# A change to a kernel

A Trainium2 kernel in raw Bass for eight cores. Each change is traced through the code before it is run; then its result is given, and at the end why.

## The inputs

From the reference program:

~~~python
kernel_name = 'mk_perceiver_d1_seqx_r4_063c63'
~~~

The reference program's inputs, by name, type and shape, before any split over the cores:

~~~text
x: float32 [4, 256, 256]
ctx_1024: float32 [4, 4096, 256]
mask_BxS2_bf0: bool [4, 4096]
L0_xattn_Wq: float32 [256, 256]
L0_xattn_bq: float32 [256]
L0_xattn_Wkv: float32 [256, 512]
L0_xattn_bkv: float32 [512]
L0_xattn_Wout: float32 [256, 256]
L0_xattn_bout: float32 [256]
L0_attn_Wq: float32 [256, 256]
L0_attn_Wk: float32 [256, 256]
L0_attn_Wv: float32 [256, 256]
L0_attn_Wo: float32 [256, 256]
L0_attn_W_gamma: float32 [16]
L0_attn_b_gamma: float32 [16]
L0_attn_W_lambda: float32 [16]
L0_attn_b_lambda: float32 [16]
L0_ffn_gate_w: float32 [8, 256]
L0_ffn_wg: float32 [8, 128, 256]
L0_ffn_wu: float32 [8, 128, 256]
L0_ffn_wd: float32 [8, 256, 128]
L0_ffn_sg: float32 [128, 256]
L0_ffn_su: float32 [128, 256]
L0_ffn_sd: float32 [256, 128]
~~~

## The kernel

This version passes the check below. Parts that the changes do not touch are left out, as marked.

~~~python
from contextlib import ExitStack
import numpy as np
import concourse.bass as bass
import concourse.mybir as mybir
F32 = mybir.dt.float32
F32R = mybir.dt.float32r
BF16 = mybir.dt.bfloat16
U8 = mybir.dt.uint8
ALU = mybir.AluOpType
ACT = mybir.ActivationFunctionType
AX = mybir.AxisListType
CORES = 8
P = 128
B, T, D = 4, 256, 256
S = 4096
H, HD = 16, 16
NC = D // P
NQ = T // P
OWN = 1
CH = 512
NCH = S // CH
KT = S // P
HP = P // HD
PAIRS = H // 2
HALF = S // 2
STEPS_PAIR = 16
STEPS = PAIRS * STEPS_PAIR
BLOCKS = 2 * NQ * NCH
ROW = 64
AUX = 3
USED = AUX + 3 * HD
K_PARTS = (0, 0, 1)
SLOTS = 6
PROBS = 4
RAW = 2
PARTS = 4
LAG = 2
LOWS = 4
SCALE = HD ** -0.5
LN_EPS = 1e-5
NORM_EPS2 = 1e-24
E, F = 8, 128
GROUPS = E // 2
HPB = 4
KS = D + H
SPLIT_PASSES = [(w, t, c) for c in range(NC) for w, t in ((0, 0), (0, 1), (1, 0))]
FIRST_PIECES = [(0, 0, 2), (1, 0, 2), (0, 2, 4), (1, 2, 4), (0, 4, 6), (0, 6, 7), (0, 7, 8), (1, 4, 6), (1, 6, 8)]
CB = 2 * NQ
WOVEN = {(3, 0): 2, (3, 1): 2, (4, 0): 2, (4, 1): 2, (5, 0): 2, (5, 1): 2, (6, 0): 2, (6, 1): 3, (7, 0): 3, (7, 1): 2}
TRAIL = {(6, 0): 2, (6, 1): 2, (7, 0): 2, (7, 1): 0}
PRE_UNITS = sum(WOVEN.values()) + sum(TRAIL.values())
LOOP = (
# ... lines 53 to 61 left out
DRAINED = ("centre0", "centre1", "centre2", "turn_on", "wout")
# ... lines 63 to 85 left out
UNITS, ORDER = make_units()
LAST_UNIT = {p: max(n for n, u in enumerate(UNITS) if u[0] != "turn" and u[0] // BLOCKS <= p < (u[0] + u[1]) / BLOCKS) for p in range(PAIRS)}
LAST_BLOCKS = LAST_UNIT[PAIRS - 1]
TURN_UNIT = {u[1]: n for n, u in enumerate(UNITS) if u[0] == "turn"}
PIECE_START = {p * BLOCKS + CB * c0: f"piece{p}_{c0}" for p, c0, _ in FIRST_PIECES}
DRAIN_TURNS = [n for n in range(LAST_BLOCKS + 1, len(UNITS))]
WARM = {"first": 26, "acc": 3, "x1": 2, "x1T": 2, "gates": 9, "scan": 1, "mix": 4, "ln3": 7, "copy": 3}
def build(nc, x, ctxT_in, mask, carry_in, Wq, Wk, Wv, Wout, wlast_in, cols_in, rows_all, AqT, AkT, AvT, AoT, gateT, guT, downT, out):
    with ExitStack() as top:
        sems = {}
        def sem(name):
            if name not in sems:
                sems[name] = top.enter_context(nc.semaphore(name))
            return sems[name]
        def sb(name, shape, dt=F32, scope=top):
            return scope.enter_context(nc.sbuf_tensor(name, shape, dt))
        ps = top.enter_context(nc.psum_tensor("ps", [P, 8, 512], F32))
# ... lines 103 to 114 left out
        zerob = sb("zerob", [P, P], BF16)
        scratch = ExitStack()
        q_high = [sb(f"q_high{i}", [P, T], F32R, scope=scratch) for i in range(2)]
        scratch.close()
        o_un = sb("o_un", [P, 512])[:, 0:(H - 2) * NQ * (HD + 1)].rearrange("p (h q c) -> p h q c", h=H - 2, q=NQ)
        carry = sb("carry", [H, 1])
# ... lines 121 to 123 left out
        scrap = sb("scrap", [P, 1])
        scratch = ExitStack()
        sxn = sb("sxn", [P, NQ, D], scope=scratch)
        scratch.close()
        wout_sb = sb("wout_sb", [P, NC, D])
        scratch = ExitStack()
        q_cut = [sb(f"q_cut{i}", [P, T], scope=scratch) for i in range(2)]
        scratch.close()
        accS = sb("accS", [P, T])
        mean_of = sb("mean_of", [P, P])
        sb("behind_q_cut", [P, P])
        region = ExitStack()
        ctx_high = [sb(f"ctx_high{i}", [P, NC, CH], F32R, scope=region) for i in range(PARTS)]
        ctx_low = [sb(f"ctx_low{i}", [P, NC, CH], F32R, scope=region) for i in range(PARTS)]
        region.close()
        late = ExitStack()
        third = [sb(f"kslot{4 + i}", [P, HALF], F32R, scope=late) for i in range(2)]
        aqT = sb("aqT", [P, NC, D], scope=late)
        akx = sb("akx", [P, NC, KS], scope=late)
        avT = sb("avT", [P, NC, D], scope=late)
        aoT = sb("aoT", [P, NC, D], scope=late)
        starts = sb("starts", [P, HPB, P], scope=late)
        block_mask = sb("block_mask", [P, HP, HD], scope=late)
        spread = sb("spread", [H, H, HD], scope=late)
        wlast = sb("wlast", [P, 2, D + 2], scope=late)
        late.close()
        sb("region", [P, 2 * PARTS * NC * CH])
        keys = ExitStack()
        kp0 = sb("kp0", [P, 2, S], F32R, scope=keys)
        keys.close()
        last = ExitStack()
        gu = sb("gu", [P, NC, GROUPS * 512 + 256], scope=last)
        wd = sb("wd", [P, E + 1, D], scope=last)
        ao_pad = sb("ao_pad", [P, HPB, D], scope=last)
        gT = sb("gT", [P, NC, E], scope=last)
        lower = sb("lower", [P, E, E], scope=last)
        zeros = sb("zeros", [H, P], scope=last)
        last.close()
        sb("keys", [P, 2 * S])
        loop = ExitStack()
        scratch = ExitStack()
        wk = [sb(f"wk_{n}", [P, NC, D], F32R, scope=scratch) for n in ("high", "low")]
        wv = [sb(f"wv_{n}", [P, NC, D], F32R, scope=scratch) for n in ("high", "low")]
        scratch.close()
        late_p = [sb(f"pT{i}", [P, 4, T], scope=loop) for i in range(2, PROBS)]
        mask_u8 = sb("mask_u8", [KT, P], U8, scope=loop)
        mrow = sb("mrow", [KT, P], scope=loop)
        kslot0 = sb("kslot0", [P, HALF], F32R, scope=loop)
        scratch = ExitStack()
        wk_sb = sb("wk_sb", [P, NC, D], scope=scratch)
        wv_sb = sb("wv_sb", [P, NC, D], scope=scratch)
        wq_sb = sb("wq_sb", [P, NC, D], scope=scratch)
        sxnT = sb("sxnT", [P, NC, T], scope=scratch)
        scratch.close()
        kslot1 = sb("kslot1", [P, HALF], F32R, scope=loop)
        kslot2 = sb("kslot2", [P, HALF], F32R, scope=loop)
        scratch = ExitStack()
        wqx = sb("wqx", [P, NC, PAIRS * P], scope=scratch)
        scratch.close()
        kslot3 = sb("kslot3", [P, HALF], F32R, scope=loop)
        kslot = [kslot0, kslot1, kslot2, kslot3, *third]
        qall = sb("qall", [P, PAIRS, T], F32R, scope=loop)
        pm = sb("pm", [P, PAIRS * BLOCKS], scope=loop)
        nm = sb("nm", [P, 2, 2 * NQ], scope=loop)
        mt = sb("mt", [P, 2, NQ, P], scope=loop)
        raw = ExitStack()
        ctx_raw = [sb(f"ctx_raw{i}", [P, NC, CH], scope=raw) for i in range(RAW)]
        raw.close()
        pT = [sb(f"pT{i}", [P, 4, T], scope=loop) for i in range(2)] + late_p
        keys = ExitStack()
        kp1 = sb("kp1", [P, 2, S], F32R, scope=keys)
        keys.close()
        ahead_of = ExitStack()
        on = sb("on", [P, NQ, D], scope=ahead_of)
        onT = sb("onT", [P, NC, T], scope=ahead_of)
        rden = sb("rden", [P, NQ, H - 2], scope=ahead_of)
        ahead_of.close()
        sb("keys1", [P, 2 * S], scope=loop)
        kp = [kp0, kp1]
        vall = sb("vall", [P, H, KT, HD + 1], scope=loop)
        loop.close()
        rec = ExitStack()
        rlast = sb("rlast", [P, NQ, 2], scope=rec)
        x1T = sb("x1T", [P, NC, T], scope=rec)
        k_sb = sb("k_sb", [P, NQ, D], scope=rec)
        ksq = sb("ksq", [P, NQ, D], scope=rec)
        kk = sb("kk", [P, NQ, D], scope=rec)
        v_front = sb("v_front", [P, D], scope=rec)
        vT = sb("vT", [P, NC, P], scope=rec)
        qT = sb("qT", [P, NC, P], scope=rec)
        q_half = [sb(f"q_half{i}", [P, NC, P], scope=rec) for i in range(2)]
        qF = sb("qF", [P, NC, P], scope=rec)
        sm = {n: sb("sm_" + n, [P, NQ * H], scope=rec) for n in ("ss", "rn", "t", "rr", "den", "rho", "kscale")}
        gate_in = sb("gate_in", [P, 2, NQ, H], scope=rec)
        gate_ex = sb("gate_ex", [P, 2, NQ, H], scope=rec)
        floor2 = sb("floor2", [P, NQ], scope=rec)
        rho_own = sb("rho_own", [P, H], scope=rec)
        rhoT = sb("rhoT", [H, NQ, P], scope=rec)
        to_end = sb("to_end", [H, P], scope=rec)
        since = sb("since", [H, P], scope=rec)
        aff = [sb(f"aff{i}", [P, HPB, P], scope=rec) for i in range(3)]
        dec = [sb(f"dec{i}", [P, HPB, P], scope=rec) for i in range(4)]
        state = sb("state", [P, NC, P], scope=rec)
        yT = sb("yT", [P, HPB, P], scope=rec)
        yfT = sb("yfT", [P, NC, P], scope=rec)
        xn3 = sb("xn3", [P, D], scope=rec)
        xn3T = sb("xn3T", [P, NC, P], scope=rec)
        lg = sb("lg", [P, E], scope=rec)
        pr = sb("pr", [P, E], scope=rec)
        mx1 = sb("mx1", [P, 1], scope=rec)
        sum1 = sb("sum1", [P, 1], scope=rec)
        ahead = sb("ahead", [P, E, E], scope=rec)
        tie = sb("tie", [P, E, E], scope=rec)
        rank = sb("rank", [P, E], scope=rec)
        cw = sb("cw", [P, E], scope=rec)
        silu = sb("silu", [P, E + 1, F], scope=rec)
        h_sb = sb("h_sb", [P, E + 1, F], scope=rec)
        hT = sb("hT", [P, E + 1, P], scope=rec)
        out_sb = sb("out_sb", [P, D], scope=rec)
        rec.close()
        block = top.enter_context(nc.Block())
        NCK = 2 * NCH
        FILL = 16 * 2 * len(K_PARTS)
        LATE = (8 + HPB) * 16
        def key_bank(c):
            return 4 if c == 1 else 2
        def unit_bank(n):
            if n < PRE_UNITS:
                return 6 if n % 2 else 4
            return 6 if UNITS[n][0] == "turn" or UNITS[n][1] == 1 and n != LAST_BLOCKS else 4
        def score_bank(s):
            return 2 - 2 * (s % 2)
        def read_ahead(n):
            return max(m for m in range(n) if unit_bank(m) == unit_bank(n)) + 1
        def half_slot(pair, half):
            return (2 * pair + half) % SLOTS
        def low_done(c):
            return (sem("ctx_low_first"), c + 1) if c < LOWS else (sem("ctx_low_rest"), c - LOWS + 1)
        @block.sync
        def _(sp):
            def load_chunk(c):
                if c >= RAW:
                    sp.wait_ge(*low_done(c - RAW))
                sp.dma_start(ctx_raw[c % RAW][:, :, :], ctxT_in[c]).then_inc(sem(f"ctx_loaded{c % RAW}"), 16)
            def key_rows(pair, dst, dst_lo, lo, hi, done):
                g, p0 = divmod(2 * pair, HP)
                for a in range(2):
                    for r, part in enumerate(K_PARTS):
                        row = ROW * a + AUX + HD * r
                        sp.dma_start(dst[row:row + HD, dst_lo:dst_lo + hi - lo].bitcast(F32),
                                     kp[g][p0 + a:P:HP, part, lo:hi].bitcast(F32)).then_inc(done, 16)
            def piece(pair, c0, c1):
                sp.wait_ge(sem("k_low"), NC * c1 - 1)
                key_rows(pair, kslot[half_slot(pair, c0 // 4)], c0 * CH % HALF, c0 * CH, c1 * CH, sem(f"piece{pair}_{c0}"))
            def fill(pair, half):
                i = half_slot(pair, half)
                key_rows(pair, kslot[i], 0, half * HALF, (half + 1) * HALF, sem(f"slot_filled{i}"))
            def mask_rows(half):
                sp.wait_ge(sem("slot_ones"), 2 * half + 2)
                for a in range(2):
                    sp.dma_start(kslot[half][ROW * a:ROW * a + 1, :].bitcast(F32).rearrange("o (c k) -> o c k", k=P),
                                 mrow[half * KT // 2:(half + 1) * KT // 2, :]).then_inc(sem(f"aux_rows{half}"), 16)
            def copy_aux(half, i):
                sp.wait_ge(sem(f"aux_rows{half}"), 32)
                for a in range(2):
                    sp.dma_start(kslot[i][ROW * a:ROW * a + AUX, :].bitcast(F32),
                                 kslot[half][ROW * a:ROW * a + AUX, :].bitcast(F32)).then_inc(sem(f"aux_rows{i}"), 16)
# ... lines 291 to 324 left out
            sp.wait_ge(sem("v_evacuated"), NCK)
            for dst, src in ((aqT, AqT), (akx, AkT), (avT, AvT), (aoT, AoT)):
                sp.dma_start(dst[:, :, 0:D], src.rearrange("(c p) n -> p c n", p=P)).then_inc(sem("late_loaded"), 16)
            sp.dma_start(wlast[:, :, :], wlast_in).then_inc(sem("late_loaded"), 16)
            for pair in range(3, PAIRS):
                for half in range(2):
                    sp.wait_ge(sem("s2_done"), STEPS_PAIR * (pair - 3) + STEPS_PAIR // 2 * (half + 1))
                    fill(pair, half)
                if pair == 4:
                    for i in range(2):
                        sp.wait_ge(sem(f"slot_filled{half_slot(2, i)}"), FILL)
                        sp.wait_ge(sem(f"slot_filled{half_slot(3, i)}"), FILL)
                    for q, c0, _ in FIRST_PIECES:
                        sp.wait_ge(sem(f"piece{q}_{c0}"), FILL)
                    sp.dma_start(gT[:, :, :], gateT.rearrange("(c p) n -> p c n", p=P)).then_inc(sem("late_loaded"), 16)
                    sp.dma_start(gu[:, :, :], guT.rearrange("(c p) n -> p c n", p=P)).then_inc(sem("late_loaded"), 16)
                    sp.dma_start(wd[:, :, :], downT.rearrange("e f d -> f e d")).then_inc(sem("late_loaded"), 16)
                    sp.wait_ge(sem("ao_padded"), 1)
                    for hh in range(HPB):
                        sp.dma_start(ao_pad[32 * hh:32 * hh + HD, :, :],
                                     AoT.rearrange("(b a r e) o -> b r e a o", a=4, r=2, e=HD)[hh // 2, hh % 2]).then_inc(sem("late_loaded"), 16)
            sp.wait_ge(sem("late_loaded"), LATE)
            sp.wait_ge(sem("out_ready"), 1)
            sp.dma_start(out, out_sb[:, :]).then_inc(sem("out_stored"), 16)
            sp.wait_ge(sem("out_stored"), 16)
        @block.gpsimd
        def _(pool):
            pool.memset(identb[:, :], 0.0).then_inc(sem("pool_const"), 1)
            pool.memset(ident[:, :], 0.0).then_inc(sem("pool_const"), 1)
            pool.memset(mhalf[:, :], -0.5).then_inc(sem("pool_const"), 1)
            pool.memset(mt[:, :, :, :], 0.0).then_inc(sem("pool_const"), 1)
# ... lines 356 to 361 left out
            def slot_ones(half):
                for a in range(2):
                    pool.memset(kslot[half][ROW * a:ROW * a + AUX, :].bitcast(F32), 1.0).then_inc(sem("slot_ones"), 1)
                    pool.wait_ge(sem("slot_ones"), 2 * half + a + 1)
            pool.wait_ge(sem("mt_ones"), 1)
            slot_ones(0)
            def inverse_root(name, n):
                pool.wait_ge(sem(name + "_var"), 1)
                pool.tensor_tensor(rstd[:, 0:n], veps[:, 0:n], mhalf[:, 0:n], ALU.pow).then_inc(sem(name + "_root"), 1)
            def split_low(c):
                pool.wait_ge(sem("ctx_highs"), c + 1)
                if c >= PARTS:
                    pool.wait_ge(sem("v_proj"), 2 * (c - PARTS + 1))
                pool.tensor_tensor(ctx_low[c % PARTS][:, :, :], ctx_raw[c % RAW][:, :, :], ctx_high[c % PARTS][:, :, :].bitcast(F32),
                                   ALU.subtract).then_inc(sem("ctx_low_rest"), 1)
            def query_cut(pair):
                pool.wait_ge(sem("q_high"), pair + 1)
                if pair >= 2:
                    pool.wait_ge(sem("q_done"), pair - 1)
                pool.tensor_scalar(q_cut[pair % 2][:, :], q_high[pair % 2][:, :].bitcast(F32), low_col, 1.0, ALU.mult,
                                   ALU.mult).then_inc(sem("q_cut"), 1)
# ... lines 383 to 388 left out
            pool.wait_ge(sem("wv_high"), 1)
            pool.tensor_tensor(wv[1][:, :, :], wv_sb[:, :, :], wv[0][:, :, :].bitcast(F32), ALU.subtract).then_inc(sem("wv_low"), 1)
            pool.memset(vall[:, :, :, HD], 1.0).then_inc(sem("v_ones"), 1)
            pool.wait_ge(sem("cols_loaded"), 16)
# ... lines 393 to 400 left out
            def split_max(pair):
# ... lines 402 to 411 left out
                pool.wait_ge(part, 2 * pair + 1)
                pool.tensor_tensor(lows, own, highs, ALU.subtract).then_inc(part, 1)
            def constants():
                made = sem("made")
                for m, v in ((spread, 0.0), (starts, 0.0), (block_mask, 1.0)):
                    pool.memset(m[:, :, :], v).then_inc(made, 1)
                pool.memset(mean_of[:, :], 1.0 / D).then_inc(made, 1)
                pool.wait_ge(made, 4)
                pool.affine_select(out=spread[:, :, :], in_=spread[:, :, :], compare_op=ALU.not_equal, fill=1.0, base=0,
                                   pattern=[[-1, H], [0, HD]], channel_multiplier=1).then_inc(made, 1)
                pool.affine_select(out=starts[:, :, :], in_=starts[:, :, :], compare_op=ALU.not_equal, fill=1.0, base=0,
                                   pattern=[[0, HPB], [-1, P]], channel_multiplier=1).then_inc(made, 1)
                pool.affine_select(out=block_mask[:, :, :], in_=block_mask[:, :, :], compare_op=ALU.is_ge, fill=0.0, base=0,
                                   pattern=[[-HD, HP], [0, HD]], channel_multiplier=1).then_inc(made, 1)
                pool.wait_ge(made, 7)
                pool.affine_select(out=block_mask[:, :, :], in_=block_mask[:, :, :], compare_op=ALU.is_ge, fill=0.0, base=HD - 1,
                                   pattern=[[HD, HP], [0, HD]], channel_multiplier=-1).then_inc(sem("consts"), 1)
                pool.wait_ge(sem("bc_loaded"), 32)
                for i, by in ((0, -1.0 / HD), (1, -1.0), (2, 1.0 / HD)):
                    pool.tensor_scalar(gl_bc[:, i, :], gl_bc[:, i, :], by, 1.0, ALU.mult, ALU.mult).then_inc(sem("gates_scaled"), 1)
            def last_constants():
                for i in range(2):
                    pool.wait_ge(sem(f"slot_filled{half_slot(2, i)}"), FILL)
                    pool.wait_ge(sem(f"slot_filled{half_slot(3, i)}"), FILL)
                for q, c0, _ in FIRST_PIECES:
                    pool.wait_ge(sem(f"piece{q}_{c0}"), FILL)
                pool.memset(zeros[:, :], 0.0).then_inc(sem("last_made"), 1)
                pool.memset(lower[:, :, :], 1.0).then_inc(sem("last_made"), 1)
                pool.wait_ge(sem("last_made"), 2)
                pool.affine_select(out=lower[:, :, :], in_=lower[:, :, :], compare_op=ALU.is_gt, fill=0.0, base=0,
                                   pattern=[[1, E], [-1, E]], channel_multiplier=0).then_inc(sem("consts"), 1)
                pool.wait_ge(sem("consts"), 2)
                pool.memset(ao_pad[:, :, :], 0.0).then_inc(sem("ao_padded"), 1)
            for pair in range(PAIRS):
                split_max(pair)
                if pair == 1:
                    pool.wait_ge(sem("v_evacuated"), NCK)
                    constants()
                if pair == 3:
                    last_constants()
            inverse_root("ln2", NQ)
            tok_heads = lambda t, q: t[:, q, :].rearrange("p (h e) -> p h e", h=H)
            def scale_keys(q):
                return pool.tensor_tensor(tok_heads(kk, q), tok_heads(k_sb, q),
                                          sm["kscale"][:, q * H:(q + 1) * H].unsqueeze(2).broadcast_to([P, H, HD]), ALU.mult)
            def weight(hg):
                pool.wait_ge(sem("affinity_copied"), hg + 1)
                pool.wait_ge(sem("scan_done"), hg + 1)
                pool.tensor_tensor(dec[hg][:, :, :], dec[hg][:, :, :], aff[hg][:, :, :], ALU.mult).then_inc(sem("weighted_first"), 1)
            pool.wait_ge(sem("kscale"), 1)
            pool.wait_ge(sem("rk_ready"), NQ)
            scale_keys(OWN).then_inc(sem("kk_ready"), 1)
            weight(0)
            weight(1)
            pool.wait_ge(sem("kscale"), 2)
            scale_keys(0).then_inc(sem("kk_ready"), 1)
# ... lines 468 to 470 left out
        def _(pe):
            def transpose(dst, src, idt, **k):
                return pe.matmul(dst, src, idt, start=True, stop=True, is_transpose=True, **k)
            def turn_tiles(name, bank, src):
                for c in range(NC):
                    for t in range(NQ):
                        m = transpose(ps[:, bank, (c * NQ + t) * P:(c * NQ + t + 1) * P], src[:, t, c * P:(c + 1) * P], ident[:, :])
                m.then_inc(sem(name), 1)
            def keep_zero(n, bank):
                for _ in range(n):
                    m = pe.matmul(ps[:, bank, :], zerob[:, :], identb[:, :].unsqueeze(1).broadcast_to([P, 4, P]), start=True, stop=True)
                return m
            def keep_warm(n, bank):
                for _ in range(n):
                    pe.matmul(ps[:, bank, :], identb[:, :], identb[:, :].unsqueeze(1).broadcast_to([P, 4, P]), start=True, stop=True)
            def project_keys(c, g):
                if g == 0:
                    pe.wait_ge(*low_done(c))
                if c >= 2:
                    pe.wait_ge(sem("k_low"), (1 if c == 2 else 2 * c - 1) + g)
                for n, (wi, ti, dc) in enumerate(SPLIT_PASSES):
                    part = (ctx_high, ctx_low)[ti][c % PARTS]
                    m = pe.matmul(ps[:, key_bank(c) + g, :], wk[wi][:, dc, g * P:(g + 1) * P], part[:, dc, :],
                                  start=n == 0, stop=n == len(SPLIT_PASSES) - 1)
                m.then_inc(sem("k_proj"), 1)
            def project_values(c, half):
                if c == 0:
                    pe.wait_ge(sem("wv_low"), 1)
                else:
                    pe.wait_ge(sem("v_evacuated"), 2 * c - 1 + half)
                for j in range(2):
                    t = 2 * half + j
                    for n, (wi, ti, dc) in enumerate(SPLIT_PASSES):
                        part = (ctx_high, ctx_low)[ti][c % PARTS]
                        m = pe.matmul(ps[:, half, j * D:(j + 1) * D], part[:, dc, t * P:(t + 1) * P], wv[wi][:, dc, :],
                                      start=n == 0, stop=n == len(SPLIT_PASSES) - 1)
                m.then_inc(sem("v_proj"), 1)
            def project_queries(pair):
                if pair >= 2:
                    pe.wait_ge(sem("q_done"), pair - 1)
                for c in range(NC):
                    m = pe.matmul(ps[:, 6 + pair % 2, 0:T], wqx[:, c, pair * P:(pair + 1) * P], sxnT[:, c, :],
                                  start=c == 0, stop=c == NC - 1)
                m.then_inc(sem("q_proj"), 1)
            def max_block(g, bank):
                pair, b = divmod(g, BLOCKS)
                kc, qt, a = b // 4, b // 2 % 2, b % 2
                rows = slice(ROW * a, ROW * a + USED)
                return pe.matmul(ps[:, bank, :], qall[rows, pair, qt * P:(qt + 1) * P],
                                 kslot[half_slot(pair, kc // 4)][rows, kc % 4 * CH:(kc % 4 + 1) * CH], start=True, stop=True)
            def unit(n):
# ... lines 522 to 530 left out
                for g in range(g0, g0 + blocks):
                    pair, b = divmod(g, BLOCKS)
                    if g in PIECE_START:
                        pe.wait_ge(sem(PIECE_START[g]), FILL)
                        pe.wait_ge(sem(f"aux_rows{half_slot(pair, b // 16)}"), 32)
                    elif pair >= 2 and b % 16 == 0:
                        i = half_slot(pair, b // 16)
                        pe.wait_ge(sem(f"slot_filled{i}"), FILL * ((pair - 2) // 3 + 1))
                        pe.wait_ge(sem(f"aux_rows{i}"), 32)
                    m = max_block(g, bank + g - g0)
                m.then_inc(sem("unit_filled"), 1)
            def turn_acc(pair, bank):
                pe.wait_ge(sem("acc_copied"), pair + 1)
                for qt in range(NQ):
                    m = transpose(ps[:, bank, qt * P:(qt + 1) * P], accS[:, qt * P:(qt + 1) * P], ident[:, :])
                m.then_inc(sem("unit_filled"), 1)
            def turn_max(pair):
                pe.wait_ge(sem("mt_parts"), 2 * pair + 2)
                if pair:
                    pe.wait_ge(sem("exp_done"), STEPS_PAIR * pair - 1)
                else:
                    pe.wait_ge(sem("k_low"), NCK)
                for qt in range(NQ):
                    m = transpose(ps[:, score_bank(STEPS_PAIR * pair), qt * P:(qt + 1) * P], mt[:, pair % 2, qt, :], ident[:, :])
                m.then_inc(sem("mt_turned"), 1)
# ... lines 556 to 571 left out
            def weigh(s):
                pair, u = divmod(s, STEPS_PAIR)
                pe.wait_ge(sem("exp_done"), s + 1)
                if s == 0:
                    pe.wait_ge(sem("acc_zero"), 1)
                    pe.wait_ge(sem("v_ones"), 1)
                if u == 0 and pair:
                    pe.wait_ge(sem("acc_copied"), pair)
                for i in range(4):
                    m = pe.matmul(ps[32 * i:32 * i + HD + 1, 7, 0:T], vall[:, 2 * pair + i // 2, 2 * u + i % 2, :],
                                  pT[s % PROBS][:, i, :], start=u == 0, stop=u == STEPS_PAIR - 1, tile_position=(0, 32 * i))
                m.then_inc(sem("pv_done"), 1)
            def centre(i):
                pe.wait_ge(sem("late_loaded"), LATE)
                pe.wait_ge(sem("consts"), 1)
                pe.wait_ge(sem("unit_read"), LAST_BLOCKS + 1)
                if i:
                    pe.wait_ge(sem("centred"), i)
                w = (aqT, akx, avT)[i]
                for c in range(NC):
                    m = pe.matmul(ps[:, 4, 0:D], mean_of[:, :], w[:, c, 0:D], start=c == 0, stop=c == NC - 1)
                m.then_inc(sem("drained"), 1)
# ... lines 594 to 670 left out
            for t in range(NQ):
                pe.wait_ge(sem("xT_ready"), t + 1)
                if t == 0:
                    pe.wait_ge(sem("keys_summed"), 1)
# ... lines 675 to 686 left out
            def head_of(hg, hh):
                return HP * (hh // 2) + 2 * hg + hh % 2
            def decay_rows(hg):
                if hg >= 2:
                    pe.wait_ge(sem("scan_done"), hg - 1)
                for hh in range(HPB):
                    h = head_of(hg, hh)
                    m = transpose(ps[:, 6 + hg % 2, hh * P:(hh + 1) * P], rho_own[:, h:h + 1].broadcast_to([P, P]), ident[:, :])
                m.then_inc(sem("decay_rows"), 1)
# ... lines 696 to 722 left out
            def mix(hg):
                if hg < 3:
                    pe.wait_ge(sem("weighted_first"), hg + 1)
                else:
                    pe.wait_ge(sem("weighted_rest"), 1)
                if hg:
                    pe.wait_ge(sem("yT_ready"), hg)
                for hh in range(HPB):
                    h = head_of(hg, hh)
                    m = pe.matmul(ps[32 * hh:32 * hh + HD, 5, hg * P:(hg + 1) * P], kk[:, OWN, h * HD:(h + 1) * HD], dec[hg][:, hh, :],
                                  start=True, stop=True, tile_position=(0, 32 * hh))
                m.then_inc(sem("mixed"), 1)
            def y_part(hg):
                pe.wait_ge(sem("yT_ready"), hg + 1)
                if hg == 0:
                    pe.wait_ge(sem("scan_done"), 4)
                return pe.matmul(ps[:, 7, 0:D], yT[:, hg, :], ao_pad[:, hg, :], start=hg == 0, stop=hg == 3)
            pe.wait_ge(sem("kk_ready"), 1)
            pe.wait_ge(sem("mix_zero"), 1)
# ... lines 742 to 755 left out
            mix(2)
            y_part(0)
            y_part(1)
            mix(3)
            pe.wait_ge(sem("yf_ready"), 1)
            for g in range(NC):
                pe.matmul(ps[:, 7, 0:D], yfT[:, g, :], aoT[:, g, :], start=False, stop=False)
            y_part(2)
            y_part(3).then_inc(sem("y_proj"), 1)
            keep_warm(WARM["ln3"], 6)
            pe.wait_ge(sem("ln3_centred"), 1)
            for c in range(NC):
                m = transpose(ps[:, 3, c * P:(c + 1) * P], xn3[:, c * P:(c + 1) * P], ident[:, :])
            m.then_inc(sem("x_turned"), 1)
            keep_warm(WARM["copy"], 6)
            pe.wait_ge(sem("xT_ready"), NQ + 1)
            for c in range(NC):
                m = pe.matmul(ps[:, 7, 0:E], xn3T[:, c, :], gT[:, c, :], start=c == 0, stop=c == NC - 1)
            m.then_inc(sem("logits"), 1)
            def gate_up(i):
                width = 256 if i == GROUPS else 512
                for c in range(NC):
                    m = pe.matmul(ps[:, i, 0:width], xn3T[:, c, :], gu[:, c, i * 512:i * 512 + width],
                                  start=c == 0, stop=c == NC - 1)
                m.then_inc(sem("gu_done"), 1)
            def turn_hidden(i):
                bank = (5, 6, 0, 1, 2)[i]
                experts = (E,) if i == GROUPS else (2 * i, 2 * i + 1)
                pe.wait_ge(sem("h_ready"), experts[-1] + 1)
                for n, e in enumerate(experts):
                    m = transpose(ps[:, bank, n * P:(n + 1) * P], h_sb[:, e, :], ident[:, :])
                m.then_inc(sem("h_turned"), 1)
            def down(i):
                pe.wait_ge(sem("hT_ready"), i + 1)
                if i == 0:
                    pe.wait_ge(sem("logits_read"), 1)
                for e in ((E,) if i == GROUPS else (2 * i, 2 * i + 1)):
                    m = pe.matmul(ps[:, 7, 0:D], hT[:, e, :], wd[:, e, :], start=e == 0, stop=e == E)
                return m
            gate_up(0)
            gate_up(1)
            gate_up(2)
            gate_up(3)
            turn_hidden(0)
            gate_up(GROUPS)
            turn_hidden(1)
            down(0)
            turn_hidden(2)
            down(1)
            turn_hidden(3)
            down(2)
            turn_hidden(GROUPS)
            down(3)
            down(GROUPS).then_inc(sem("down_done"), 1)
        @block.scalar
        def _(act):
            def copy(dst, src):
                return act.activation(dst, src, ACT.Copy)
            act.dma_start(cols[:, :], cols_in).then_inc(sem("cols_loaded"), 16)
            act.dma_start(wq_sb[:, :, :], Wq).then_inc(sem("wq_loaded"), 16)
            def split_high(c):
                act.wait_ge(sem(f"ctx_loaded{c % RAW}"), 16 * (c // RAW + 1))
                if c >= PARTS:
                    act.wait_ge(sem("v_proj"), 2 * (c - PARTS + 1))
                copy(ctx_high[c % PARTS][:, :, :], ctx_raw[c % RAW][:, :, :]).then_inc(sem("ctx_highs"), 1)
            def key_high(c, g):
                act.wait_ge(sem("k_proj"), 2 * c + g + 1)
                act.activation(kp[g][:, 0, c * CH:(c + 1) * CH], ps[:, key_bank(c) + g, :], ACT.Identity,
                               bias=bk_col[:, g:g + 1]).then_inc(sem("k_high"), 1)
            def values(c, half):
                act.wait_ge(sem("v_proj"), 2 * c + half + 1)
                kt = 4 * c + 2 * half
                copy(vall[:, :, kt:kt + 2, 0:HD].rearrange("p h k e -> p k h e"),
                     ps[:, half, :].rearrange("p (k h e) -> p k h e", k=2, h=H)).then_inc(sem("v_evacuated"), 1)
            def query_high(pair):
                act.wait_ge(sem("q_proj"), pair + 1)
                if pair >= 2:
                    act.wait_ge(sem("q_cut"), pair - 1)
                act.activation(q_high[pair % 2][:, :], ps[:, 6 + pair % 2, 0:T], ACT.Identity,
                               bias=bq_col[:, pair:pair + 1]).then_inc(sem("q_high"), 1)
            act.wait_ge(sem("wk_loaded"), 16)
            copy(wk[0][:, :, :], wk_sb[:, :, :]).then_inc(sem("wk_high"), 1)
            split_high(0)
            split_high(1)
            act.wait_ge(sem("wv_loaded"), 16)
            copy(wv[0][:, :, :], wv_sb[:, :, :]).then_inc(sem("wv_high"), 1)
            act.wait_ge(sem("cols_loaded"), 16)
            key_high(0, 0)
# ... lines 844 to 847 left out
            act.wait_ge(sem("ln1_turned"), 1)
            copy(sxnT[:, :, :], ps[:, 7, :].rearrange("p (c t) -> p c t", c=NC)).then_inc(sem("ln1T_ready"), 1)
            query_high(0)
            split_high(3)
# ... lines 852 to 869 left out
            def qrow(pair):
                act.wait_ge(sem("mt_turned"), pair + 1)
                for a in range(2):
                    copy(qall[ROW * a:ROW * a + AUX, pair, :],
                         ps[ROW * a:ROW * a + AUX, score_bank(STEPS_PAIR * pair), 0:T]).then_inc(sem("qrow_ready"), 1)
            for c in range(NCH - LAG, NCH):
# ... lines 876 to 879 left out
            for s in range(STEPS + 2):
                pair, u = divmod(s, STEPS_PAIR)
                if s < STEPS:
# ... lines 883 to 885 left out
                    act.activation(pT[s % PROBS][:, :, :], ps[:, score_bank(s):score_bank(s) + 2, :].rearrange(
                        "p a (j t) -> p (a j) t", j=2), ACT.Exp, scale=SCALE).then_inc(sem("exp_done"), 1)
                if u == 1 and pair >= 1:
                    act.wait_ge(sem("pv_done"), s - 1)
                    if pair >= 2:
                        act.wait_ge(sem("unit_filled"), TURN_UNIT[pair - 2] + 1)
                    copy(accS[:, :], ps[:, 7, 0:T]).then_inc(sem("acc_copied"), 1)
                if u == STEPS_PAIR - 1 and pair + 1 < PAIRS:
                    qrow(pair + 1)
            act.activation(scrap[:, :], ident[:, 0:1], ACT.Sqrt)
            for t in range(NQ):
                act.wait_ge(sem("x_turned"), t + 1)
                copy(x1T[:, :, t * P:(t + 1) * P], ps[:, 5 - t, 0:NC * P].rearrange("p (c t) -> p c t", c=NC)).then_inc(sem("xT_ready"), 1)
            for t in range(NQ):
                act.wait_ge(sem("rk_proj"), t + 1)
                act.activation(ksq[:, t, :], ps[:, 6 + t, 0:D], ACT.Square).then_inc(sem("rk_squared"), 1)
            for t in range(NQ):
                copy(k_sb[:, t, :], ps[:, 6 + t, 0:D]).then_inc(sem("rk_ready"), 1)
            act.wait_ge(sem("kn_var"), 1)
            act.activation(sm["t"][:, :], sm["ss"][:, :], ACT.Sqrt).then_inc(sem("kn_sqrt"), 1)
            act.activation(scrap[:, :], ident[:, 0:1], ACT.Exp)
            def queries(i):
                act.activation(q_half[i][:, :, :], ps[:, 5, 0:T].rearrange("p (g t) -> p g t", g=NC), ACT.Copy,
                               scale=half_rows[:, i:i + 1]).then_inc(sem("qv_copied"), 1)
# ... lines 910 to 912 left out
            act.activation(gate_ex[:, :, :, :], gate_in[:, :, :, :], ACT.Exp).then_inc(sem("gate_exp"), 1)
            copy(vT[:, :, :], ps[:, 5, T:2 * T].rearrange("p (g t) -> p g t", g=NC)).then_inc(sem("qv_copied"), 1)
            act.wait_ge(sem("vf_proj"), 1)
            copy(v_front[:, :], ps[:, 4, 0:D]).then_inc(sem("vf_ready"), 1)
            queries(1)
            copy(qT[:, :, :], ps[:, 5, 0:T].rearrange("p (g t) -> p g t", g=NC)).then_inc(sem("qv_copied"), 1)
            act.wait_ge(sem("rho_turned"), 1)
            copy(rhoT[:, :, :], ps[0:H, 4, 0:T].rearrange("p (q t) -> p q t", q=NQ)).then_inc(sem("rhoT_ready"), 1)
            act.wait_ge(sem("affinity"), 1)
            for hg in range(HPB - 1):
                copy(aff[hg][:, :, :], ps[:, hg, :].rearrange("p (h t) -> p h t", h=HPB)).then_inc(sem("affinity_copied"), 1)
            def mixed(hg):
                act.wait_ge(sem("mixed"), hg + 1)
                copy(yT[:, hg, :], ps[:, 5, hg * P:(hg + 1) * P]).then_inc(sem("yT_ready"), 1)
            mixed(0)
            mixed(1)
            act.wait_ge(sem("front_done"), 1)
            copy(yfT[:, :, :], ps[:, 6, 0:T].rearrange("p (g t) -> p g t", g=NC)).then_inc(sem("yf_ready"), 1)
            mixed(2)
            mixed(3)
            act.wait_ge(sem("x_turned"), NQ + 1)
            copy(xn3T[:, :, :], ps[:, 3, 0:T].rearrange("p (c t) -> p c t", c=NC)).then_inc(sem("xT_ready"), 1)
            act.wait_ge(sem("lg_shifted"), 1)
            act.activation(pr[:, :], lg[:, :], ACT.Exp).then_inc(sem("lg_exp"), 1)
            def gated(i):
                act.wait_ge(sem("gu_done"), i + 1)
                width = 1 if i == GROUPS else 2
                act.activation(silu[:, 2 * i:2 * i + width, :], ps[:, i, 0:width * F].rearrange("p (e f) -> p e f", e=width),
                               ACT.Silu, scale=rstd[:, 0:1]).then_inc(sem("silu_done"), 1)
            def hidden(i):
                act.wait_ge(sem("h_turned"), i + 1)
                n = 1 if i == GROUPS else 2
                copy(hT[:, 2 * i:2 * i + n, :], ps[:, (5, 6, 0, 1, 2)[i], 0:n * P].rearrange("p (e t) -> p e t", e=n)).then_inc(sem("hT_ready"), 1)
            for i in range(GROUPS):
                gated(i)
            hidden(0)
            gated(GROUPS)
            for i in range(1, GROUPS + 1):
                hidden(i)
        @block.vector
        def _(dve):
            def refine(name, y, v, tmp):
                step = sem(name + "_newton")
                dve.wait_ge(sem(name + "_root"), 1)
                dve.scalar_tensor_tensor(out=tmp, in0=y, scalar=-0.5, in1=y, op0=ALU.mult, op1=ALU.mult).then_inc(step, 1)
                dve.wait_ge(step, 1)
                dve.tensor_tensor(tmp, tmp, v, ALU.mult).then_inc(step, 1)
                dve.wait_ge(step, 2)
                dve.scalar_tensor_tensor(out=y, in0=tmp, scalar=1.5, in1=y, op0=ALU.add, op1=ALU.mult).then_inc(step, 1)
                dve.wait_ge(step, 3)
            def moments(had, tiles):
                n = len(tiles)
                for i, src in enumerate(tiles):
                    dve.bn_stats(stats[:, i, :], src).then_inc(sem("ln_stats"), 1)
                dve.wait_ge(sem("ln_stats"), had + n)
                for i in range(n):
                    dve.bn_aggr(mv[:, i, :], stats[:, i, :]).then_inc(sem("ln_aggr"), 1)
                dve.wait_ge(sem("ln_aggr"), had + n)
            def variance(name, n):
                dve.tensor_scalar(veps[:, 0:n], mv[:, 0:n, 1], LN_EPS, None, ALU.add).then_inc(sem(name + "_var"), 1)
            def normalise(name, tiles):
                n = len(tiles)
                refine(name, rstd[:, 0:n], veps[:, 0:n], newt[:, 0:n])
                for i, (src, dst) in enumerate(tiles):
                    dve.tensor_scalar(dst, src, mv[:, i, 0:1], rstd[:, i:i + 1], ALU.subtract, ALU.mult).then_inc(sem(name + "_normed"), 1)
            def split_low(c):
                dve.wait_ge(sem("ctx_highs"), c + 1)
                dve.tensor_tensor(ctx_low[c][:, :, :], ctx_raw[c % RAW][:, :, :], ctx_high[c][:, :, :].bitcast(F32),
                                  ALU.subtract).then_inc(sem("ctx_low_first"), 1)
            def key_low(c, g):
                cols = slice(c * CH, (c + 1) * CH)
                dve.wait_ge(sem("k_high"), 2 * c + g + 1)
                dve.scalar_tensor_tensor(out=kp[g][:, 1, cols], in0=ps[:, key_bank(c) + g, :], scalar=bk_col[:, g:g + 1],
                                         in1=kp[g][:, 0, cols].bitcast(F32), op0=ALU.add, op1=ALU.subtract).then_inc(sem("k_low"), 1)
            def query(pair):
                dve.wait_ge(sem("q_cut"), pair + 1)
                dve.scalar_tensor_tensor(out=qall[:, pair, :], in0=ps[:, 6 + pair % 2, 0:T], scalar=bq_col[:, pair:pair + 1],
                                         in1=q_cut[pair % 2][:, :], op0=ALU.add, op1=ALU.subtract).then_inc(sem("q_done"), 1)
            def read_unit(n):
                g0, blocks = UNITS[n]
# ... lines 993 to 1010 left out
            dve.wait_ge(sem("wk_high"), 1)
            dve.tensor_tensor(wk[1][:, :, :], wk_sb[:, :, :], wk[0][:, :, :].bitcast(F32), ALU.subtract).then_inc(sem("wk_low"), 1)
            split_low(0)
            dve.wait_ge(sem("x_loaded"), 16)
# ... lines 1015 to 1050 left out
            def centre(i):
                w = (aqT, akx, avT)[i]
                dve.wait_ge(sem("drained"), i + 1)
                dve.tensor_tensor(w[:, :, 0:D], w[:, :, 0:D], ps[:, 4, 0:D].unsqueeze(1).broadcast_to([P, NC, D]),
                                  ALU.subtract).then_inc(sem("centred"), 1)
            read_unit(DRAIN_TURNS[0])
            centre(0)
# ... lines 1058 to 1064 left out
            for i in range(SLOTS):
                dve.wait_ge(sem(f"slot_filled{i}"), FILL * 2)
            dve.wait_ge(sem("unit_read"), len(UNITS))
            dve.reciprocal(rden[:, :, :], o_q[:, :, :, HD]).then_inc(sem("on_parts"), 1)
# ... lines 1069 to 1081 left out
            for t in range(NQ):
# ... lines 1083 to 1085 left out
                for a in range(2):
                    dve.wait_ge(sem("last_proj"), 2 * t + a + 1)
                    dve.scalar_tensor_tensor(out=x_sb[:, t, :], in0=ps[:, 2 * t + a, 0:D], scalar=rlast[:, t, a:a + 1], in1=x_sb[:, t, :],
                                             op0=ALU.mult, op1=ALU.add).then_inc(sem("x1_ready" if a else "x1_part"), 1)
                    if a == 0:
                        dve.wait_ge(sem("x1_part"), 2 * t + 2)
# ... lines 1092 to 1097 left out
            def chain(name, ins):
                step_n[name] = step_n.get(name, 0) + 1
                ins.then_inc(sem(name), 1)
                dve.wait_ge(sem(name), step_n[name])
# ... lines 1102 to 1133 left out
            def scan(hg):
                dve.wait_ge(sem("decay_rows"), hg + 1)
                dve.tensor_tensor_scan(flat(dec[hg][:, :, :]), ps[:, 6 + hg % 2, :], flat(starts[:, :, :]), 0.0,
                                       ALU.mult, ALU.add).then_inc(sem("scan_done"), 1)
            def weight(hg):
                dve.wait_ge(sem("affinity"), 1)
                dve.wait_ge(sem("scan_done"), hg + 1)
                dve.tensor_tensor(flat(dec[hg][:, :, :]), flat(dec[hg][:, :, :]), ps[:, hg, :], ALU.mult).then_inc(sem("weighted_rest"), 1)
# ... lines 1142 to 1152 left out
            dve.tensor_tensor(qF[:, :, :], ps[:, 4, P:3 * P].rearrange("p (g t) -> p g t", g=NC), qT[:, :, :], ALU.mult).then_inc(sem("qF_ready"), 1)
            scan(3)
            dve.wait_ge(sem("state_made"), 1)
            dve.tensor_tensor(state[:, :, :], ps[:, 4, P:3 * P].rearrange("p (g k) -> p g k", g=NC),
                              block_mask[:, :, :].rearrange("p h e -> p (h e)").unsqueeze(1).broadcast_to([P, NC, P]),
                              ALU.mult).then_inc(sem("state_masked"), 1)
            weight(3)
            dve.wait_ge(sem("y_proj"), 1)
            dve.scalar_tensor_tensor(out=x_sb[:, OWN, :], in0=ps[:, 7, 0:D], scalar=rstd[:, OWN:OWN + 1], in1=x_sb[:, OWN, :],
                                     op0=ALU.mult, op1=ALU.add).then_inc(sem("x2_ready"), 1)
            dve.wait_ge(sem("x2_ready"), 1)
            moments(2 * NQ, [x_sb[:, OWN, :]])
            dve.tensor_scalar(xn3[:, :], x_sb[:, OWN, :], mv[:, 0, 0:1], None, ALU.subtract).then_inc(sem("ln3_centred"), 1)
            variance("ln3", 1)
            refine("ln3", rstd[:, 0:1], veps[:, 0:1], newt[:, 0:1])
            dve.wait_ge(sem("logits"), 1)
            dve.tensor_scalar(lg[:, :], ps[:, 7, 0:E], rstd[:, 0:1], None, ALU.mult).then_inc(sem("logits_read"), 1)
            dve.wait_ge(sem("logits_read"), 1)
            chain("route", dve.tensor_reduce(mx1[:, :], lg[:, :], AX.X, ALU.max))
            dve.tensor_scalar(lg[:, :], lg[:, :], mx1[:, :], None, ALU.subtract).then_inc(sem("lg_shifted"), 1)
            dve.wait_ge(sem("lg_exp"), 1)
            chain("route", dve.tensor_reduce(sum1[:, :], pr[:, :], AX.X, ALU.add))
            chain("route", dve.reciprocal(sum1[:, :], sum1[:, :]))
            chain("route", dve.tensor_scalar(pr[:, :], pr[:, :], sum1[:, :], None, ALU.mult))
            other = pr[:, :].unsqueeze(1).broadcast_to([P, E, E])
            own = pr[:, :].unsqueeze(2).broadcast_to([P, E, E])
            dve.tensor_tensor(ahead[:, :, :], other, own, ALU.is_gt).then_inc(sem("ahead"), 1)
            dve.tensor_tensor(tie[:, :, :], other, own, ALU.is_equal).then_inc(sem("ahead"), 1)
            dve.wait_ge(sem("ahead"), 2)
            chain("route", dve.tensor_tensor(tie[:, :, :], tie[:, :, :], lower[:, :, :], ALU.mult))
            chain("route", dve.tensor_tensor(ahead[:, :, :], ahead[:, :, :], tie[:, :, :], ALU.add))
            chain("route", dve.tensor_reduce(rank[:, :], ahead[:, :, :], AX.X, ALU.add))
            chain("route", dve.scalar_tensor_tensor(out=cw[:, :], in0=rank[:, :], scalar=1.5, in1=pr[:, :], op0=ALU.is_lt, op1=ALU.mult))
            chain("route", dve.tensor_scalar(cw[:, :], cw[:, :], rstd[:, 0:1], None, ALU.mult))
            for i in range(GROUPS + 1):
                dve.wait_ge(sem("silu_done"), i + 1)
                width = 1 if i == GROUPS else 2
                for k in range(width):
                    e = 2 * i + k
                    dve.scalar_tensor_tensor(out=h_sb[:, e, :], in0=silu[:, e, :], scalar=rstd[:, 0:1] if e == E else cw[:, e:e + 1],
                                             in1=ps[:, i, (width + k) * F:(width + k + 1) * F], op0=ALU.mult, op1=ALU.mult).then_inc(sem("h_ready"), 1)
            dve.wait_ge(sem("down_done"), 1)
            dve.tensor_tensor(out_sb[:, :], ps[:, 7, 0:D], x_sb[:, OWN, :], ALU.add).then_inc(sem("out_ready"), 1)
def kernel(x, ctx_1024, mask_BxS2_bf0, L0_xattn_Wq, L0_xattn_bq, L0_xattn_Wkv, L0_xattn_bkv, L0_xattn_Wout, L0_xattn_bout,
# ... lines 1197 to 1202 left out
    wg, wu, sg, su = (np.asarray(w) for w in (L0_ffn_wg, L0_ffn_wu, L0_ffn_sg, L0_ffn_su))
    gu = [w[e].T for i in range(GROUPS) for w in (wg, wu) for e in (2 * i, 2 * i + 1)] + [sg.T, su.T]
    bkv, Wkv = np.asarray(L0_xattn_bkv), np.asarray(L0_xattn_Wkv)
    tiles = lambda w: w.reshape(NC, P, -1).transpose(1, 0, 2)
# ... lines 1207 to 1221 left out
    shared = {
# ... lines 1223 to 1227 left out
        "AvT": a(np.asarray(L0_attn_Wv).T), "AoT": a(np.asarray(L0_attn_Wo).T),
        "gateT": a(np.asarray(L0_ffn_gate_w).T), "guT": a(np.concatenate(gu, axis=1)),
        "downT": a(np.concatenate([np.asarray(L0_ffn_wd).transpose(0, 2, 1), np.asarray(L0_ffn_sd).T[None]])),
    }
    xs, cs, ms = np.asarray(x), np.asarray(ctx_1024), np.asarray(mask_BxS2_bf0)
    maps = []
    for core in range(CORES):
# ... lines 1235 to 1240 left out
    args = [nc.dram_tensor(f"in_{n}", v.shape, mybir.dt.from_np(v.dtype), kind="ExternalInput").ap()
            for n, v in ((n, maps[0][n]) for n in ("x", "ctxT", "mask", "carry", *shared))]
    o = nc.dram_tensor("own_out", (P, D), F32, kind="ExternalOutput").ap()
# ... lines 1244 to 1248 left out
~~~

## The check

Each version is built for the chip and then run in the instruction-level simulator with its race detector on. The run must end, and the outputs must be finite and agree with the reference within bounds. A version can fail by a data race, a semaphore race, a deadlock, NaN or inf, wrong values, a read of memory that it has not written, or a refusal by the build. The simulator fills memory that was never written with NaN and refuses most reads of bytes that still belong to an earlier tile.

## Change 1, to the kernel above

~~~diff
--- before.py
+++ after.py
@@ -152,7 +152,10 @@
         kp0 = sb("kp0", [P, 2, S], F32R, scope=keys)
         keys.close()
         last = ExitStack()
-        gu = sb("gu", [P, NC, GROUPS * 512 + 256], scope=last)
+        raw_gu = ExitStack()
+        gu = sb("gu", [P, NC, GROUPS * 512 + 256], scope=raw_gu)
+        raw_gu.close()
+        gu_low = sb("gu_low", [P, NC, GROUPS * 512 + 256], F32R, scope=last)
         wd = sb("wd", [P, E + 1, D], scope=last)
         ao_pad = sb("ao_pad", [P, HPB, D], scope=last)
         gT = sb("gT", [P, NC, E], scope=last)
@@ -197,6 +200,7 @@
         on = sb("on", [P, NQ, D], scope=ahead_of)
         onT = sb("onT", [P, NC, T], scope=ahead_of)
         rden = sb("rden", [P, NQ, H - 2], scope=ahead_of)
+        gu_high = sb("gu_high", [P, NC, GROUPS * 512 + 256], F32R, scope=ahead_of)
         ahead_of.close()
         sb("keys1", [P, 2 * S], scope=loop)
         kp = [kp0, kp1]
@@ -228,6 +232,8 @@
         yfT = sb("yfT", [P, NC, P], scope=rec)
         xn3 = sb("xn3", [P, D], scope=rec)
         xn3T = sb("xn3T", [P, NC, P], scope=rec)
+        xn3_high = sb("xn3_high", [P, NC, P], F32R, scope=rec)
+        xn3_low = sb("xn3_low", [P, NC, P], F32R, scope=rec)
         lg = sb("lg", [P, E], scope=rec)
         pr = sb("pr", [P, E], scope=rec)
         mx1 = sb("mx1", [P, 1], scope=rec)
@@ -244,7 +250,7 @@
         block = top.enter_context(nc.Block())
         NCK = 2 * NCH
         FILL = 16 * 2 * len(K_PARTS)
-        LATE = (8 + HPB) * 16
+        LATE = (7 + HPB) * 16
         def key_bank(c):
             return 4 if c == 1 else 2
         def unit_bank(n):
@@ -337,7 +343,7 @@
                     for q, c0, _ in FIRST_PIECES:
                         sp.wait_ge(sem(f"piece{q}_{c0}"), FILL)
                     sp.dma_start(gT[:, :, :], gateT.rearrange("(c p) n -> p c n", p=P)).then_inc(sem("late_loaded"), 16)
-                    sp.dma_start(gu[:, :, :], guT.rearrange("(c p) n -> p c n", p=P)).then_inc(sem("late_loaded"), 16)
+                    sp.dma_start(gu[:, :, :], guT.rearrange("(c p) n -> p c n", p=P)).then_inc(sem("gu_loaded"), 16)
                     sp.dma_start(wd[:, :, :], downT.rearrange("e f d -> f e d")).then_inc(sem("late_loaded"), 16)
                     sp.wait_ge(sem("ao_padded"), 1)
                     for hh in range(HPB):
@@ -449,6 +455,14 @@
                     constants()
                 if pair == 3:
                     last_constants()
+            for i in range(SLOTS):
+                pool.wait_ge(sem(f"slot_filled{i}"), FILL * 2)
+            pool.wait_ge(sem("gu_loaded"), 16)
+            for c in range(NC):
+                pool.tensor_copy(gu_high[:, c, :], gu[:, c, :]).then_inc(sem("gu_parts"), 1)
+            pool.wait_ge(sem("gu_parts"), NC)
+            for c in range(NC):
+                pool.tensor_tensor(gu_low[:, c, :], gu[:, c, :], gu_high[:, c, :].bitcast(F32), ALU.subtract).then_inc(sem("gu_parts"), 1)
             inverse_root("ln2", NQ)
             tok_heads = lambda t, q: t[:, q, :].rearrange("p (h e) -> p h e", h=H)
             def scale_keys(q):
@@ -768,16 +782,26 @@
                 m = transpose(ps[:, 3, c * P:(c + 1) * P], xn3[:, c * P:(c + 1) * P], ident[:, :])
             m.then_inc(sem("x_turned"), 1)
             keep_warm(WARM["copy"], 6)
+            def gate_up_part(i, x_part, w_part):
+                width = 256 if i == GROUPS else 512
+                for c in range(NC):
+                    m = pe.matmul(ps[:, i, 0:width], x_part[:, c, :], w_part[:, c, i * 512:i * 512 + width],
+                                  start=x_part is xn3_high and w_part is gu_high and c == 0, stop=x_part is xn3_low and c == NC - 1)
+                return m
+            def gate_up(i):
+                gate_up_part(i, xn3_high, gu_high)
+                gate_up_part(i, xn3_high, gu_low)
+                gate_up_part(i, xn3_low, gu_high).then_inc(sem("gu_done"), 1)
+            pe.wait_ge(sem("gu_parts"), 2 * NC)
             pe.wait_ge(sem("xT_ready"), NQ + 1)
+            gate_up_part(0, xn3_high, gu_high)
+            pe.wait_ge(sem("xT_ready"), NQ + 2)
             for c in range(NC):
                 m = pe.matmul(ps[:, 7, 0:E], xn3T[:, c, :], gT[:, c, :], start=c == 0, stop=c == NC - 1)
             m.then_inc(sem("logits"), 1)
-            def gate_up(i):
-                width = 256 if i == GROUPS else 512
-                for c in range(NC):
-                    m = pe.matmul(ps[:, i, 0:width], xn3T[:, c, :], gu[:, c, i * 512:i * 512 + width],
-                                  start=c == 0, stop=c == NC - 1)
-                m.then_inc(sem("gu_done"), 1)
+            gate_up_part(0, xn3_high, gu_low)
+            pe.wait_ge(sem("x3_low"), 1)
+            gate_up_part(0, xn3_low, gu_high).then_inc(sem("gu_done"), 1)
             def turn_hidden(i):
                 bank = (5, 6, 0, 1, 2)[i]
                 experts = (E,) if i == GROUPS else (2 * i, 2 * i + 1)
@@ -792,7 +816,6 @@
                 for e in ((E,) if i == GROUPS else (2 * i, 2 * i + 1)):
                     m = pe.matmul(ps[:, 7, 0:D], hT[:, e, :], wd[:, e, :], start=e == 0, stop=e == E)
                 return m
-            gate_up(0)
             gate_up(1)
             gate_up(2)
             gate_up(3)
@@ -931,7 +954,8 @@
             mixed(2)
             mixed(3)
             act.wait_ge(sem("x_turned"), NQ + 1)
-            copy(xn3T[:, :, :], ps[:, 3, 0:T].rearrange("p (c t) -> p c t", c=NC)).then_inc(sem("xT_ready"), 1)
+            for dst in (xn3_high, xn3T):
+                copy(dst[:, :, :], ps[:, 3, 0:T].rearrange("p (c t) -> p c t", c=NC)).then_inc(sem("xT_ready"), 1)
             act.wait_ge(sem("lg_shifted"), 1)
             act.activation(pr[:, :], lg[:, :], ACT.Exp).then_inc(sem("lg_exp"), 1)
             def gated(i):
@@ -1165,6 +1189,9 @@
             dve.tensor_scalar(xn3[:, :], x_sb[:, OWN, :], mv[:, 0, 0:1], None, ALU.subtract).then_inc(sem("ln3_centred"), 1)
             variance("ln3", 1)
             refine("ln3", rstd[:, 0:1], veps[:, 0:1], newt[:, 0:1])
+            dve.wait_ge(sem("xT_ready"), NQ + 1)
+            dve.tensor_tensor(xn3_low[:, :, :], ps[:, 3, 0:T].rearrange("p (c t) -> p c t", c=NC), xn3_high[:, :, :].bitcast(F32),
+                              ALU.subtract).then_inc(sem("x3_low"), 1)
             dve.wait_ge(sem("logits"), 1)
             dve.tensor_scalar(lg[:, :], ps[:, 7, 0:E], rstd[:, 0:1], None, ALU.mult).then_inc(sem("logits_read"), 1)
             dve.wait_ge(sem("logits_read"), 1)
~~~

### Trace

1. Diff, in order.
- `gu` (raw) is now in a scope closed at once, and `gu_low` (F32R) lies on its bytes.
- `gu_high` is added inside the `keys1` region.
- `xn3_high` and `xn3_low` are added to `rec`, shifting later `rec` buffers.
- `LATE` falls from 8+HPB to 7+HPB, and the `gu` DMA now raises `gu_loaded`.
- Pool gains slot waits, two `tensor_copy` and two subtracts on `gu_parts`.
- PE gets `gate_up_part` in three passes, with bank 0 started before the logits in bank 7. The lone `gate_up(0)` goes.
- ACT copies bank 3 twice, each copy raising `xT_ready`.
- DVE reads bank 3 into `xn3_low`, raising `x3_low`.

2. Space of `last`, in fp32 words. `gu_low` 2·2304=4608, `wd` 2304, `ao_pad` 1024, `gT` 16, `lower` 64, `zeros` 128 give 8144, against 8192 in `keys`. The first four offsets are as before. Space of `keys1`: 512+512+28+4608=5660, under 8192, so `gu_high` stays short of `vall`.

3. Does `rec` now reach `gu_high`? Loop offsets: `late_p` 2048, mask and `mrow` 160, four slots 8192, `qall` 2048, `pm` 256, `nm` 8, `mt` 512, `pT` 2048. So `kp1` begins near 15272. `rec` up to `xn3T` sums to 9590, the two new tiles bring 10102, and `out_sb` ends near 13976. That leaves over 1,200 words clear. `xn3_high` and `xn3_low` fall in `kslot3`. The last slot reads are PE matmuls issued long before `x_turned`, and the Trainium skill (TensorE) states that matmuls complete in program order, so ACT's write is ordered. `hT` now also crosses `mt` and `pT[0]`, whose last readers are PE instructions of the attention loop.

4. `kp1` readers against the `gu_high` write. Fills per slot: pairs 2 and 5 use slots 4,5; pairs 3 and 6 use 0,1; pairs 4 and 7 use 2,3. Each slot gets two fills, FILL=96, final value 192. Pool waits `FILL * 2` on all six, so every DMA that reads `kp1` has landed. The writers of `kp1` end at `k_low` 16, which `turn_max(0)` waits for before any score step. This closes.

5. Can Pool hang there? The last fill waits `s2_done` ≥ 16·4+16=80, long before the final step. Pool has already issued `split_max(7)`, its last duty to the loop. `gu_loaded` comes from the pair-4 block, whose `ao_padded` wait is met by `last_constants` at pair 3. No cycle appears in the printed lines.

6. `late_loaded`: four weights, `wlast`, `gT`, `wd`, four `ao_pad` pieces make 11 DMAs, or 176. `LATE`=(7+4)·16=176. `gu_loaded` has one DMA of 16. Both agree.

7. Pool split. `gu_high[:, c]` is cast from `gu`; `pool.wait_ge(sem("gu_parts"), NC)` stands between that and the read back. The subtract then writes `gu_low[:, c]` exactly over `gu[:, c]`, same element positions, and c=1 touches other bytes than c=0. All operands are in SBUF, legal for GpSimd. `gu` bytes come from the DMA and are read under that name before the overwrite. PE waits `gu_parts` ≥ 4 before any gate matmul.

8. Accumulation in bank 0. The first pass has start at c=0 on high·high. The logits go to bank 7, whose start clears only that bank. Then high·low uses start False, and low·high stops at c=1. The identity tests `x_part is xn3_high` and `w_part is gu_high` are both true only for the first pass. Banks 1 to 4 have the same sequence. Dropped low·low is of second order. Operands are F32R on both sides, widths 512 and 256, each within one bank.

9. PE reads. `xn3_high` is covered by `xT_ready` ≥ 3, `xn3T` by ≥ 4, and `xn3_low` by `x3_low` ≥ 1. Writing bank 0 after `xT_ready` 3 follows ACT's `aff[0]` copy in ACT's order. `gate_up(3)` overwrites bank 3 after both `xT_ready` 4 and `x3_low`, so it meets neither reader.

10. Bank 3 readers among themselves. ACT runs
`for dst in (xn3_high, xn3T): copy(dst[:, :, :], ps[:, 3, 0:T]...).then_inc(sem("xT_ready"), 1)`.
The first copy brings `xT_ready` to 3; the second, which brings it to 4, reads bank 3 again on all 128 partitions. DVE runs `dve.wait_ge(sem("xT_ready"), NQ + 1)`, i.e. 3, and then `dve.tensor_tensor(xn3_low..., ps[:, 3, 0:T]...)`. Is DVE's read held behind ACT's second copy by anything? The wait covers value 3 only, and `refine` before it depends on Pool's root, not on ACT. Nor does ACT wait for `x3_low` before its second copy. So the two reads are unordered in either direction.

11. Is a pair of reads harmless? No bytes change, so as plain memory access it is. But the Trainium skill (PSUM) says any two of the three engines on one bank × quadrant at once collide, ScalarE-read with VectorE-read included, with wrong data and an error. Timing makes overlap likely: DVE may pass its wait the moment the first copy ends, exactly when the second begins, if its Newton steps are finished.

12. Do the printed neighbours show such pairs elsewhere? `key_low` waits `k_high` before reading ACT's bank; `query` waits `q_cut`, which follows `q_high`; the `h_sb` step waits `silu_done`. ACT copies `aff` from banks 0 to 2 while DVE's `weight(3)` uses bank 3. Each of those is ordered or in another bank, so step 10 is a new kind of access.

13. DVE operand rules: one PSUM input and one SBUF input to an SBUF output, all at partition 0, so legal. `xn3_low` is written before PE's first read. ln3's root request on Pool is in left-out lines and not altered.

14. Weighing. Space, counts, accumulation and buffer lifetimes all close. What remains is the unordered ACT and DVE access to PSUM bank 3 after `xT_ready` reaches 3. Doubt lies in whether the detector counts two reads of one bank. The forecast is a PSUM bank conflict, reported as a data race.

Verdict before the run: it fails with a data race (chance of passing: 39 in 100).

### Result

The version failed with a data race.

~~~text
PsumBankConflict: PSUM bank conflict (core 0): DVE READ(ps) and the earlier Activation READ(ps) both use PSUM bank 3, partitions 0-31, and nothing orders them: the earlier instruction is Activation instruction #231 and engine DVE is only synchronized with Activation instructions through #230.
Prior Instruction I-3478 : ACT Activation out=[dt.float32@xn3T_set:[[256, 128], [1, 256]]] in=[dt.float32@ps_set+1536:[[4096, 128], [1, 256]], 0, 1, 0] func=ActivationFunctionType.Copy  update:S[xT_ready]++1
Current Instruction I-4081 : DVE TensorTensor wait:S[xT_ready]>=3 out=[dt.float32r@xn3_low_set:[[256, 128], [1, 256]]] in=[dt.float32@ps_set+1536:[[4096, 128], [1, 256]], dt.float32@xn3_high_set:[[256, 128], [1, 256]]] op=AluOpType.subtract  update:S[x3_low]++1
~~~

## Trying a fix

Step 10 already found this fault. The message's prior instruction I-3478 is ACT's second bank 3 copy, into `xn3T`, Activation instruction #231; I-4081 is DVE's subtract into `xn3_low`. DVE's wait for `xT_ready` >= 3 covers only #230, the `xn3_high` copy. The subtract must wait for `NQ + 2`.

~~~diff
--- before.py
+++ after.py
@@ -1190,5 +1190,5 @@
             variance("ln3", 1)
             refine("ln3", rstd[:, 0:1], veps[:, 0:1], newt[:, 0:1])
-            dve.wait_ge(sem("xT_ready"), NQ + 1)
+            dve.wait_ge(sem("xT_ready"), NQ + 2)
             dve.tensor_tensor(xn3_low[:, :, :], ps[:, 3, 0:T].rearrange("p (c t) -> p c t", c=NC), xn3_high[:, :, :].bitcast(F32),
                               ALU.subtract).then_inc(sem("x3_low"), 1)
~~~

`xT_ready` reaches 4 only once both ACT copies have ended, so DVE's read of bank 3 follows both. ACT's copies wait only for `x_turned`, so no cycle arises, and the count of 4 is reached. `gate_up(3)` still follows `x3_low`. The remaining risk is a second fault hidden behind this one, in the `gu_high` space, the reused slots or the split products' values; the trace closes these, so a pass is likely. Chance of passing: 85 in 100.

The patched version passed the check.

The run confirms that the wait for `NQ + 2` orders the two bank 3 reads and that the bounds hold; the patched version was not run on a chip. The patch cures the fault and keeps the whole split. It gives up any overlap of DVE's subtract with ACT's copy into `xn3T`, which bank 3 does not allow. Making ACT's second copy wait for `x3_low` would also order the two reads; that was not run.

## Why change 1 failed

The deciding rule is that two engines may not access one PSUM bank × quadrant at once, two reads included. It comes from the Trainium skill (PSUM). Before the change ACT read bank 3 here with a single copy, and DVE had no read of it between that copy and `gate_up(3)`.

A chip would be harmed when the two reads overlap: the skill page measured ScalarE-read against VectorE-read raising `PSUM_COLLISION`, with colliding reads mostly returning wrong data. This kernel was not run on a chip.

The trace in hindsight. The forecast was right. Step 10 decided it, with the exact pair of reads and the value 3 against 4, and step 11 supplied the rule.

Step 3 is false in "`hT` now also crosses `mt`". Before the change `hT` spanned words 12080 to 13232, and `mt` lies at 12712 to 13224, so it was crossed already. `pT[0]` too was crossed already, by eight words; `hT` now spans 12592 to 13744.

Step 5 rested partly on left-out code, the body of `split_max`. Step 10's remark on ln3's `refine` rested on a Pool root in left-out lines.

The result settles step 14's doubt: the detector does count two reads of one bank. The patched version keeps the layout, counts and accumulation of steps 2 to 9, and it passed the check.

To carry over. When a PSUM evacuation is split into several copies that raise one semaphore, check that another engine's access to the same bank and quadrants is ordered before or after each of those copies, not merely after the copy whose output it needs.
